# A change to a kernel

A Trainium2 kernel in raw Bass. Each change is traced through the code before it is run; then its result is given, and at the end why.

## The inputs

From the reference program:

~~~python
kernel_name = 'mk_adaln_d4_jaxref_r8_7a2975'
~~~

The reference program's inputs, by name, type and shape:

~~~text
L0_attn_x: float32 [8, 256, 128]
L0_attn_W_qkv: float32 [128, 384]
L0_attn_b_qkv: float32 [384]
L0_attn_W_out: float32 [128, 128]
L0_attn_b_out: float32 [128]
L0_ffn_norm1_w: float32 [128]
L0_ffn_norm2_w: float32 [128]
L0_ffn_Wq: float32 [128, 128]
L0_ffn_Wdkv: float32 [64, 128]
L0_ffn_Wuk: float32 [128, 64]
L0_ffn_Wuv: float32 [128, 64]
L0_ffn_Wo: float32 [128, 128]
L0_ffn_ln_g: float32 [64]
L0_ffn_ln_b: float32 [64]
L0_ffn_gate_w: float32 [4, 128]
L0_ffn_gate_b: float32 [4]
L0_ffn_W1: float32 [4, 512, 128]
L0_ffn_b1: float32 [4, 512]
L0_ffn_W2: float32 [4, 128, 512]
L0_ffn_b2: float32 [4, 128]
L0_c: float32 [8, 128]
L0_wmod: float32 [128, 768]
L1_attn_Wq: float32 [128, 128]
L1_attn_bq: float32 [128]
L1_attn_Wk: float32 [128, 128]
L1_attn_bk: float32 [128]
L1_attn_Wv: float32 [128, 128]
L1_attn_bv: float32 [128]
L1_attn_Wo: float32 [128, 128]
L1_attn_bo: float32 [128]
L1_attn_entropy_ema: float32 [16]
L1_attn_entropy_threshold: float32 [16]
L1_ffn_router_w: float32 [32, 128]
L1_ffn_router_bias: float32 [32]
L1_ffn_gate_w: float32 [32, 128, 128]
L1_ffn_up_w: float32 [32, 128, 128]
L1_ffn_down_w: float32 [32, 128, 128]
L1_ffn_sgate_w: float32 [512, 128]
L1_ffn_sup_w: float32 [512, 128]
L1_ffn_sdown_w: float32 [128, 512]
L1_c: float32 [8, 128]
L1_wmod: float32 [128, 768]
L2_attn_wq: float32 [128, 128]
L2_attn_bq: float32 [128]
L2_attn_wk: float32 [128, 128]
L2_attn_bk: float32 [128]
L2_attn_wv: float32 [128, 128]
L2_attn_bv: float32 [128]
L2_attn_wo: float32 [128, 128]
L2_attn_bo: float32 [128]
L2_ffn_proj: float32 [128, 16]
L2_ffn_C1: float32 [16, 64]
L2_ffn_Win1: float32 [129, 64]
L2_ffn_Wout1: float32 [512, 64]
L2_ffn_C2: float32 [16, 64]
L2_ffn_Win2: float32 [513, 64]
L2_ffn_Wout2: float32 [128, 64]
L2_c: float32 [8, 128]
L2_wmod: float32 [128, 768]
L3_attn_ln_gamma: float32 [128]
L3_attn_ln_beta: float32 [128]
L3_attn_w_qkv: float32 [128, 3072]
L3_attn_w_out: float32 [1024, 128]
L3_ffn_gate_w: float32 [1, 128, 8]
L3_ffn_experts: float32 [8, 128, 128]
L3_c: float32 [8, 128]
L3_wmod: float32 [128, 768]
~~~

## The kernel

This version passes the check below. Parts that the changes do not touch are left out, as marked.

~~~python
import numpy as np
from contextlib import ExitStack
import concourse.bass as bass
from concourse import mybir
F32 = mybir.dt.float32
BF16 = mybir.dt.bfloat16
F16 = mybir.dt.float16
I32 = mybir.dt.int32
U32 = mybir.dt.uint32
ALU = mybir.AluOpType
ACT = mybir.ActivationFunctionType
AX = mybir.AxisListType
P = 128
B, S, D = 8, 256, 128
# ... lines 15 to 24 left out
HD3 = 64
NG3 = H // 2
E0, C0 = 4, 4
E1, TOP1, SH1 = 32, 4, 4
EA = E1 + SH1
TILES1 = 96
PER_GROUP = 4
GROUPS1 = TILES1 // PER_GROUP
RING1 = 3
SHARED1 = SH1 * B // 2
PICKS1 = B * T * TOP1
DOWN_AT = 3 * D + 2 * E1 + 2 * EA * P
E2, R2, O2 = 16, 64, 4
E3 = 8
M3 = S // E3
ROUNDS3 = 8
LN_EPS, RMS_EPS = 1e-5, 1e-6
CLIP3 = 1e-6
MASKED = -1e30
SEARCH_LO = -2.0 ** -6
SEARCH_SPAN = 1.0 + 2.0 ** -5
# ... lines 46 to 52 stand in the diff
GROUP_WORDS = 4 * S // 2
QUADS = H // 4
QUICK_STEPS = 3
PSEUDO = 64.0
DAMPED = 0.85
# ... lines 58 to 64 stand in the diff
PASSES = {**dict.fromkeys(PHASES, B), "l1_ffn": PAIRS, "l2_ffn": PAIRS, "l3_ffn": 1, "l3_out": PAIRS}
ONCE = dict.fromkeys(PHASES, 1)
ATTN = [("wmod", 3 * D), ("wq", D), ("wk", D), ("wv", D), ("bq", 1), ("bk", 1),
        ("bv", D), ("wo", D), ("bo", D)]
ROPE = [("cosq", S), ("sinq", S), ("cosk", S), ("sink", S)]
COLUMNS = {
    "l0_attn": ATTN,
    "l0_ffn": [("wmod", 3 * D), ("n1", D), ("n2", D), ("wq", D), ("wqr", D), ("wdkv", 64),
               ("lng", 64), ("lnb", 64), ("wuk", D), ("wukr", D), ("wuv", D), ("wo", D),
               ("gate", E0), ("gateb", E0), ("w1", E0 * C0 * P), ("b1", E0 * C0), ("w2", E0 * C0 * D), ("b2", E0 * D)] + ROPE,
    "l1_attn": ATTN + [("ema", H), ("thr", H)],
    "l1_ffn": [("wmod", 3 * D), ("router", E1), ("routerb", E1), ("gate", EA * P), ("up", EA * P), ("down", EA * D)],
    "l2_attn": ATTN,
    "l2_ffn": [("wmod", 3 * D), ("proj", E2), ("c12", 2 * R2), ("win1", R2), ("win1b", 1),
               ("wout1", O2 * P), ("win2", O2 * P), ("win2b", 1), ("wout2", D)],
    "l3_attn": [("wmod", 3 * D), ("gamma", D), ("beta", D), ("wqk", NG3 * 4 * P), ("wv", H * HD3), ("wo", NG3 * D)] + ROPE,
    "l3_ffn": [("wmod", 3 * D), ("gate", E3), ("experts", E3 * D)],
}
CONSTS = [("ident", P),
          ("first", E0), ("order8", LEFT), ("karange", E2), ("kinv", E2), ("expert1", 1)]
def offsets(cols):
# ... lines 86 to 91 left out
    def __init__(self, sem, per, passes=PASSES, before=0):
        self.sem, self.per = sem, per
        self.base = {}
        total = before
        for ph in PHASES:
# ... lines 97 to 121 left out
ROUNDS = GROUP // COL_GROUPS
# ... lines 123 to 135 left out
    def __init__(self, sem, per, first=0):
        self.sem, self.per, self.first = sem, per, first
    def __call__(self, m, n):
        return (m - self.first) * self.per + n
def adaln_program(nc, x_in, c_in, const_in, ali_in, weights_in, out):
    ctx = ExitStack()
    with ctx:
# ... lines 143 to 163 left out
        def W(ph, name, rows=P):
# ... lines 165 to 207 left out
        big = sb("big", [P, ROWS1, S])
        small = [sb(f"small{i}", [P, T * E1]) for i in range(10)]
        hid = sb("hid", [P, 2, C0, T * P])
        keep, aim, low, mid, neg_mid, above, counts = (
            sb(n, [P, ROWS1]) for n in ("keep", "aim", "low", "mid", "neg_mid", "above", "counts"))
        mid_p = sb("mid_p", [P, ROWS1])
        start_half = sb("start_half", [P, ROWS1])
# ... lines 215 to 217 left out
        part, enough = (small[7][:, i * ROWS1:(i + 1) * ROWS1] for i in range(2))
        largest = small[8][:].rearrange("p (j e) -> p j e", e=LEFT)
        left, short = (small[9][:, i * ROWS1:(i + 1) * ROWS1] for i in range(2))
# ... lines 221 to 299 left out
        colsum = sb("colsum", [P, B, E3])
# ... lines 301 to 374 left out
        past = tail1[:, 6144:6400].rearrange("p (j e) -> p j e", e=LEFT)
        z_of, z_slope = tail1[:, 6400:6432], tail1[:, 6432:6464]
        same_head, in_head = tail1[:, 6464:6592], tail1[:, 6592:6608]
        gates1 = flat(probs[:])[:, 0:B * D]
        k_tokens = flat(probs[:])[:, 1024:1282].rearrange("p (t n) -> p t n", t=T)
        gram, k_sums = flat(probs[:])[:, 1282:1410], flat(probs[:])[:, 1410:1426]
        spread_q = nb[:].rearrange("p t d -> p (t d)")
        guesses = [flat(hb[:])[:, 64 * i:64 * (i + 1)].rearrange("p (u j) -> p u j", u=2) for i in range(3)]
        mean1, var1 = flat(hb[:])[:, 192:224], flat(hb[:])[:, 224:256]
        start_arg, start_step = neg_mid, mid
        sums_of = lambda b: colmax[:, ROWS1 * (b % 4):ROWS1 * (b % 4 + 1)].rearrange("p (h t) -> p h t", t=T)
        shift1, scale1 = (colsum[:].rearrange("p b e -> p (b e)")[:, i * B:(i + 1) * B] for i in range(2))
        tokens1 = O[:, 0, 0:T * D].rearrange("p (t d) -> p t d", t=T)
        kept_sum = O[:, 0, T * D:T * D + H * T].rearrange("p (t h) -> p t h", t=T)
        ones_at = lambda b: slice((HD + 1) * H * (b % 4), (HD + 1) * H * (b % 4 + 1))
        values_of = lambda b, t: V[:, t, ones_at(b)]
        minus_two = silu_b[:, 0:P // 2].bitcast(BF16)
        weighed_quad = V[:, 0, 576:576 + S]
        early_heads = 3 * H // 4
        weighed_at = ((slice(0, early_heads), pb[1][:, S:S + T * early_heads * (HD + 1)]),
                      (slice(early_heads, H), pb[1][:, 0:T * (H - early_heads) * (HD + 1)]))
        first_rows = front_n[:].rearrange("p t d -> p (t d)")
        tried_first = [first_rows[:, 64 * i:64 * (i + 1)].rearrange("p (u j) -> p u j", u=2) for i in range(2)]
        first_gain, first_base, first_side = (first_rows[:, 128 + ROWS1 * i:128 + ROWS1 * (i + 1)] for i in range(3))
# ... lines 399 to 405 stand in the diff
        keep_room = [gate_sign[:, H * i:H * (i + 1)] for i in range(5)]
        front_bank = lambda b: pb[0] if b else pb[6]
        guess_bank = lambda b: pb[5] if b else pb[6]
        feat_of = lambda b: next_feat[:] if b else front_n[:].rearrange("p t d -> p (t d)")
        every = dict.fromkeys(PHASES, 1)
        attn = ("l1_attn", "l3_attn")
        heads = dict.fromkeys(attn, H)
        n_turn = {"l1_attn": 1}
        pairs = {"l1_attn": H, "l3_attn": NG3}
        n_proj = {"l1_attn": 2, "l3_attn": 2 * NQ3}
        n_qkv = n_proj
        x_loaded, c_loaded, const_loaded, silu_done, masks_ready, stored = map(
            once, ("x_loaded", "c_loaded", "const_loaded", "silu_done", "masks_ready", "stored"))
        fixed_ready = once("fixed_ready")
        loaded = [once(f"weights_loaded_{ph}") for ph in WEIGHED]
        pass_done = signal("pass_done", **every)
        wide = ("l1_ffn", "l2_ffn", "l3_ffn")
        wide_step = once("wide_step")
        wide_silu = wide_signal("wide_silu", l1_ffn=1, l2_ffn=1)
        wide_mod = wide_signal("wide_mod", l1_ffn=2, l2_ffn=2, l3_ffn=1)
        n_wide_norm = {"l1_ffn": 3, "l2_ffn": 3, "l3_ffn": B}
# ... lines 427 to 446 left out
        probs_ready = signal("probs_ready", **heads)
# ... lines 448 to 498 left out
        keep_count = once("keep_count")
# ... lines 500 to 510 left out
        mid_ready = signal("mid_ready", l1_attn=QUICK_STEPS)
        counts_act = signal("counts_act", l1_attn=QUICK_STEPS)
# ... lines 513 to 527 left out
        sink_max, sink_next, sink_sum = map(once, ("sink_max", "sink_next", "sink_sum"))
        sink_step = keep_count
# ... lines 530 to 563 left out
        def stack_half(queue, u, sides):
            for i in sides:
                for slot, of in enumerate(SLOTS):
                    to = slice(64 * i + HD * slot, 64 * i + HD * slot + HD)
                    at = slice((2 * i + u) * HD * HALF, (2 * i + u + 1) * HD * HALF)
                    queue.dma_start(stack[to, u * HALF:(u + 1) * HALF], pair(at, *of)).then_inc(stacked[u].sem, 16)
        def expand_half(queue, m, u, sides=range(HPG)):
            for i in sides:
                for slot, of in enumerate(SLOTS):
                    to = slice(64 * i + HD * slot, 64 * i + HD * slot + HD)
                    at = slice((2 * i + u) * HD * HALF, (2 * i + u + 1) * HD * HALF)
# ... lines 575 to 591 left out
        def rows_of(h):
            return slice(64 * (h % 2), 64 * (h % 2) + STACK_ROWS), h // 2
# ... lines 594 to 609 left out
        def _(sp):
            sp.dma_start(x[:], x_in.rearrange("b (t p) d -> p (b t) d", p=P)).then_inc(x_loaded, 16)
            def load(i):
                n = DOWN_AT if WEIGHED[i] == "l1_ffn" else places[WEIGHED[i]][1]
                if WEIGHED[i] == "l0_ffn":
                    at, n_bias = places["l0_ffn"][0]["b2"]
                    end = at + n_bias
                    sp.dma_start(region[1][:, 0:at], weights_in["l0_ffn"][:, 0:at]).then_inc(loaded[i], 16)
                    sp.dma_start(region[1][:, end:n], weights_in["l0_ffn"][:, end:n]).then_inc(loaded[i], 16)
                    sp.dma_start(region[1][:, at:end], weights_in["l0_ffn"][0:1, at:end].to_broadcast([P, n_bias])).then_inc(loaded[i], 16)
# ... lines 620 to 702 left out
        def _(pool):
# ... lines 704 to 725 left out
            def wide_root(ph, g):
                (first, end), (_, _, var_w, rstd_w) = FRONT_GROUPS[g], front_room(ph)
                at = slice(T * first, T * end)
# ... lines 729 to 746 left out
            def early_root(b, ph="l3_ffn"):
                at = slice(T * b, T * b + T)
# ... lines 749 to 779 left out
            def link(ins):
                linked[0] += 1
                ins.then_inc(link_pool, 1)
                pool.wait_ge(link_pool, linked[0])
# ... lines 784 to 800 left out
            def split_qk(m):
                part = lambda r: pair_of(m, slice(0, P), r, r)
# ... lines 803 to 884 left out
                        front_root(1)
                        guess(0)
            def front_root(b, ph="l1_attn"):
                pool.wait_ge(front_var.sem, front_var(ph, b, 1))
                mean = moments[:, :, 0]
                link(nc.gpsimd.tensor_tensor(rstd[:], var[:], minus_half[:, 0:T], ALU.pow))
                link(nc.gpsimd.tensor_tensor(mean, mean, rstd[:], ALU.mult))
                nc.gpsimd.tensor_scalar(mean, mean, -1.0, None, ALU.mult).then_inc(front_rstd.sem, 1)
            def split_l1(b, ph="l1_attn"):
                part_of = lambda r: pair(slice(0, P), r, r)
                pool.wait_ge(qkv_ready.sem, qkv_ready(ph, b, 1))
                for half_in_place in stacked:
                    pool.wait_ge(half_in_place.sem, half_in_place(ph, b, 0))
                link(nc.gpsimd.tensor_copy(part_of(0), compact))
                link(nc.gpsimd.tensor_tensor(rest, compact, part_of(0), ALU.subtract))
                link(nc.gpsimd.tensor_copy(part_of(1), rest))
                nc.gpsimd.tensor_tensor(part_of(2), rest, part_of(1), ALU.subtract).then_inc(parts_ready.sem, 1)
                pool.wait_ge(parts_ready.sem, parts_ready(ph, b, 1))
            def quantiles():
                u, w, up, wp, ua, wa, power = (v[:, 0:H] for v in pows)
                spread_out = lambda v: v.rearrange("p (h t) -> p h t", t=T)
# ... lines 906 to 912 stand in the diff
                link(nc.gpsimd.tensor_tensor(wa, w, power, ALU.pow))
                link(nc.gpsimd.memset(power, TUKEY_B - 1.0))
                link(nc.gpsimd.tensor_tensor(up, u, power, ALU.pow))
                link(nc.gpsimd.tensor_tensor(wp, w, power, ALU.pow))
                link(nc.gpsimd.tensor_tensor(ua, ua, wa, ALU.subtract))
                link(nc.gpsimd.tensor_tensor(up, up, wp, ALU.add))
                link(nc.gpsimd.tensor_scalar(spread_out(z_of), all_tokens(ua), TUKEY_A, None, ALU.mult))
                link(nc.gpsimd.tensor_scalar(spread_out(z_slope), all_tokens(up), TUKEY_A * TUKEY_B * PSEUDO / S, None, ALU.mult))
            def guess(b, ph="l1_attn"):
                value, step = guesses[b % 3][:, 0, :], guesses[b % 3][:, 1, :]
                pool.wait_ge(guess_taken.sem, guess_taken(ph, b, 3))
                link(nc.gpsimd.tensor_tensor(var1, var1, start_half[:], ALU.pow))
                link(nc.gpsimd.tensor_tensor(step, var1, z_slope, ALU.mult))
                link(nc.gpsimd.tensor_tensor(value, var1, z_of, ALU.mult))
                nc.gpsimd.tensor_tensor(value, value, mean1, ALU.add).then_inc(guess_ready.sem, 1)
                pool.wait_ge(guess_ready.sem, guess_ready(ph, b, 1))
            def ask_start(b, ph="l1_attn"):
                pool.wait_ge(max_ready.sem, max_ready(ph, b, H))
                value = guesses[b % 3][:, 0, :]
                link(nc.gpsimd.tensor_tensor(start_arg[:], value, nmax[:].rearrange("p h t -> p (h t)"), ALU.add))
# ... lines 933 to 938 stand in the diff
                link(nc.gpsimd.tensor_tensor(first_gain, start_step[:], per_count, ALU.mult))
                link(nc.gpsimd.tensor_tensor(first_base, first_gain, aim_below, ALU.mult))
                nc.gpsimd.tensor_tensor(first_base, first_base, first, ALU.add).then_inc(ends_ready.sem, 1)
                pool.wait_ge(ends_ready.sem, ends_ready(ph, b, 1))
            def first_ends(b, ph="l1_attn"):
                at = b % 2
                pool.wait_ge(mid_ready.sem, mid_ready(ph, b, 1))
                first, below = tried_first[at][:, 0, :], tried_first[at][:, 1, :]
                link(nc.gpsimd.tensor_tensor(over[at][:, 0, :], first_side, start_step[:], ALU.mult))
                link(nc.gpsimd.tensor_tensor(over[at][:, 0, :], over[at][:, 0, :], first, ALU.add))
                link(nc.gpsimd.tensor_tensor(under[at][:, 0, :], over[at][:, 0, :], start_step[:], ALU.subtract))
                link(nc.gpsimd.tensor_tensor(under[at][:, 1, :], below, under_below, ALU.subtract))
                link(nc.gpsimd.tensor_tensor(under[at][:, 1, :], under[at][:, 1, :], first_side, ALU.mult))
                link(nc.gpsimd.tensor_tensor(under[at][:, 1, :], under[at][:, 1, :], under_below, ALU.add))
                link(nc.gpsimd.tensor_tensor(over[at][:, 1, :], over_below, below, ALU.subtract))
                link(nc.gpsimd.tensor_tensor(over[at][:, 1, :], over[at][:, 1, :], first_side, ALU.mult))
                nc.gpsimd.tensor_tensor(over[at][:, 1, :], over[at][:, 1, :], below, ALU.add).then_inc(ends_ready.sem, 1)
                pool.wait_ge(ends_ready.sem, ends_ready(ph, b, 2))
            def candidates(b, g, ph="l1_attn"):
                if g < CANDS:
                    pool.wait_ge(kept_ready.sem, kept_ready(ph, b, g // 2 + 1))
# ... lines 960 to 962 left out
                for two in (slice(0, 2), slice(2, 4)):
# ... lines 964 to 999 left out
            def l1_attn(ph="l1_attn"):
                split_l1(1)
                ask_start(0)
                for n in range(-1, B):
# ... lines 1004 to 1021 left out
                    if now(n + 1):
                        pool.wait_ge(mid_ready.sem, mid_ready(ph, n + 1, 2))
# ... lines 1024 to 1057 left out
        def _(pe):
# ... lines 1059 to 1113 left out
            def mask_diagonal(diagonal, hidden, n):
                w, groups = MASK_WIDTH, P // MASK_WIDTH
                for i in range(HPG):
                    for g in range(groups):
                        at, r = slice(w * g, w * g + w), (g + groups // HPG * i) % groups
                        of = slice(w * r, w * r + w)
# ... lines 1120 to 1450 left out
            def l1_scores(b, h, ph="l1_attn"):
                rows_h, g = slice(64 * (h % HPG), 64 * (h % HPG) + HD * len(SLOTS)), h // HPG
# ... lines 1453 to 1456 left out
                if n >= 3:
                    pe.wait_ge(probs_ready.sem, probs_ready(ph, b, h - 2))
# ... lines 1459 to 1462 left out
            def l1_turn_probs(b, h, ph="l1_attn"):
# ... lines 1464 to 1469 left out
                for t in range(T):
                    for k in range(T):
                        at = slice(t * S + k * P, t * S + (k + 1) * P)
                        keys = slice(k * P, (k + 1) * P)
# ... lines 1474 to 1476 left out
            def l1_weigh(b, h, ph="l1_attn"):
# ... lines 1478 to 1482 left out
                wide, part = HD + 1, slice(32 * (h % 4), 32 * (h % 4) + HD + 1)
# ... lines 1484 to 1624 left out
            def shared_rise(s, ph="l1_ffn"):
# ... lines 1626 to 1628 left out
                cols = slice((E1 + c) * P, (E1 + c + 1) * P)
# ... lines 1630 to 1799 left out
            def l3_scores(q, ph="l3_attn"):
                b, g = of3(q)
                pe.wait_ge(qkv_ready.sem, qkv_ready(ph, b, 2 * g + 2))
                if q:
                    pe.wait_ge(probs_ready.sem, probs_ready(ph, 0, 4 * q))
                for t in range(T):
                    for u in range(2):
                        for i in range(4):
                            of = slice(32 * i, 32 * (i + 1))
# ... lines 1809 to 1874 left out
            def l3_attn(ph="l3_attn"):
                for p in range(-1, N3 + 3):
# ... lines 1877 to 1893 left out
                    if p == N3:
                        pe.wait_ge(probs_ready.sem, probs_ready(ph, 0, 4 * N3))
# ... lines 1896 to 1992 left out
        def _(dve):
            V_ = nc.vector
            count = [0]
            def step(ins):
                count[0] += 1
                ins.then_inc(dve_step.sem, 1)
# ... lines 1999 to 2004 left out
            def front_step_of(ins):
                front_count[0] += 1
                ins.then_inc(front_step.sem, 1)
# ... lines 2008 to 2046 left out
            def front_end(ph, b):
                assert front_count[0] == FRONT_STEPS[ph], f"NSTEPS front {ph} {front_count[0]}"
            wide_count = [0]
            def wide_step_of(ins):
                wide_count[0] += 1
                ins.then_inc(wide_step, 1)
            def wide_settle():
                dve.wait_ge(wide_step, wide_count[0])
            def wide_stats_of(ph, g):
                (first, end), (stats_w, moments_w, var_w, _) = FRONT_GROUPS[g], front_room(ph)
                dve.wait_ge(pass_done.sem, pass_done(PHASES[PHASES.index(ph) - 1], end - 1, 2))
                for j in range(T * first, T * end):
# ... lines 2059 to 2061 left out
                for j in range(T * first, T * end):
                    wide_step_of(V_.bn_aggr(moments_w[:, j, :], stats_w[:, j, :]))
                wide_settle()
                at = slice(T * first, T * end)
                V_.tensor_scalar(var_w[:, at], moments_w[:, at, 1], LN_EPS, None, ALU.add).then_inc(wide_var_ready.sem, 1)
            def wide_norm_of(ph, g):
                (first, end), (_, moments_w, _, rstd_w) = FRONT_GROUPS[g], front_room(ph)
                dve.wait_ge(wide_rstd_ready.sem, wide_rstd_ready(ph, 0, g + 1))
                for j in range(T * first, T * end):
# ... lines 2071 to 2092 left out
            def each(row):
# ... lines 2094 to 2105 left out
            def split_step(ph, b, n):
# ... lines 2107 to 2110 left out
                part = pair(slice(0, P), n // 2, n // 2)
# ... lines 2112 to 2138 left out
            def link(ins):
                linked[0] += 1
                ins.then_inc(link_dve, 1)
# ... lines 2142 to 2167 left out
            def norm_ffn(m):
# ... lines 2169 to 2175 left out
                at = slice(m % B * D, (m % B + 1) * D)
# ... lines 2177 to 2240 left out
                link(V_.tensor_tensor(order, order, both(C("first")), ALU.mult))
# ... lines 2242 to 2351 left out
            def tokens_piped(m):
                dve.wait_ge(back_psum.sem, back_psum(m, 1))
                back = pb[7][:].rearrange("p (x c) -> p x c", c=PV_COLS)[:, :, 0:ROUNDS * (HD + 1)].rearrange("p x (i d) -> p x i d", d=HD + 1)
                each = rinv_n.rearrange("p (x i) -> p x i", i=ROUNDS)
                link(V_.reciprocal(each, back[:, :, :, HD]))
                linkup()
                for i in range(ROUNDS):
                    to = o_tokens.rearrange("p (x i a d) -> p x i a d", i=ROUNDS, a=COL_GROUPS, d=HD)[:, :, i]
                    of = back[:, :, i, 0:HD].rearrange("p (x a) d -> p x a d", a=COL_GROUPS)
                    by = each[:, :, i].rearrange("p (x a) -> p x a", a=COL_GROUPS)
# ... lines 2362 to 2462 left out
                            post_norm(m - 1)
                        if k == 5 and there(4) and is_ffn(m + 4):
                            norm_ffn(m + 4)
                    if m == 2 * B - 1 and ph == "l0_attn":
                        l1_stats(0)
                        l1_spread_silu()
                        l1_keep_counts()
                    if there(-1) and is_ffn(m - 1):
                        pick_expert(m - 1)
                        if m == 2 * B:
                            l1_stats(1)
                        for e in range(E0):
                            if e < 2:
                                add_bias(m - 1, 2 * e)
                                add_bias(m - 1, 2 * e + 1)
                            add_expert(m - 1, e)
                            if m == 2 * B and e < 3:
                                (l1_gram, l1_spread, l1_guess)[e](0)
                if ph == "l0_attn":
                    l1_take_values(0)
                    finish_ffn(2 * B - 1)
# ... lines 2484 to 2489 stand in the diff
                    dve.wait_ge(half_in_place.sem, half_in_place(2 * B, 0))
                n = [0]
                def then(ins):
                    n[0] += 1
                    ins.then_inc(keep_count, 1)
                    dve.wait_ge(keep_count, n[0])
                then(V_.memset(V[:, :, 0:4 * H * (HD + 1)], 1.0))
                then(V_.memset(k_tokens[:, :, P:P + 1], 1.0))
                for i in range(HPG):
                    then(V_.tensor_reduce(in_head.rearrange("p (u a i) -> p u a i", u=2, i=HPG)[:, :, :, i],
                                          C("ident").rearrange("p (i u d a) -> p i u a d", i=HPG, u=2, a=HALF)[:, i], AX.X, ALU.add))
                for i in range(HPG):
                    for u in range(2):
                        of = in_head.rearrange("p (u a i) -> p u a i", u=2, i=HPG)[:, u, :, i]
                        then(V_.tensor_copy(same_head.rearrange("p (i u d a) -> p i u d a", i=HPG, u=2, a=HALF)[:, i, u],
                                            of.unsqueeze(1).to_broadcast([P, HD, HALF])))
                dve.wait_ge(answered.sem, answered(ph, 0, 1))
                then(V_.tensor_scalar(e, e, 1.0, None, ALU.add))
                then(V_.reciprocal(q, e))
                then(V_.tensor_scalar(q, q, 0.9, 0.1, ALU.mult, ALU.add))
                then(V_.tensor_scalar(q, q, -1.0, 1.0, ALU.mult, ALU.add))
                then(V_.tensor_scalar(q, q, float(S), None, ALU.mult))
                then(V_.tensor_copy(keep_i[:], q))
                then(V_.tensor_copy(f, keep_i[:]))
                then(V_.tensor_tensor(kf, f, q, ALU.is_gt))
                then(V_.tensor_tensor(f, f, kf, ALU.subtract))
# ... lines 2516 to 2527 stand in the diff
                assert n[0] == KEEP_STEPS, f"KEEP {n[0]}"
            def bisect(ph, b):
                dve.wait_ge(probsT_psum.sem, probsT_psum(ph, b, 0))
                dve.wait_ge(cand_ready.sem, cand_ready(ph, b, CANDS))
                raised = [0]
                def then(ins, it):
                    raised[0] += 1
                    ins.then_inc(bisect_step.sem, 1)
                    dve.wait_ge(bisect_step.sem, bisect_step(ph, b, raised[0]) + it * BISECT_RAISES)
                link(V_.memset(low[:], SEARCH_LO))
                link(V_.memset(width[:], SEARCH_SPAN / 2))
                link(V_.memset(mid_p[:], SEARCH_LO + SEARCH_SPAN / 2))
                linkup()
                with dve.Fori(0, SEARCH_STEPS) as it:
                    for j in range(ROWS1):
                        last = V_.tensor_scalar(bisect_flags[j], row_of(b, j), mid_p[:, j:j + 1], 0.0, ALU.is_gt, ALU.add,
                                                accum_out=counts[:, j:j + 1])
                    then(last, it)
                    then(V_.tensor_tensor(above[:], counts[:], keep[:], ALU.is_ge), it)
                    then(V_.scalar_tensor_tensor(low[:], above[:], width[:, 0:1], low[:], ALU.mult, ALU.add), it)
                    then(V_.tensor_scalar(width[:], width[:], 0.5, None, ALU.mult), it)
                    then(V_.tensor_scalar(mid_p[:], low[:], width[:, 0:1], None, ALU.add), it)
                assert raised[0] == BISECT_RAISES, f"BISECT {raised[0]}"
# ... lines 2551 to 2556 left out
                for g in range(GROUPS):
# ... lines 2558 to 2564 left out
                    link(V_.tensor_tensor(counts[:, 4 * g:4 * g + 4], keep[:, 4 * g:4 * g + 4], counts[:, 4 * g:4 * g + 4], ALU.subtract))
# ... lines 2566 to 2622 left out
                dve.wait_ge(guess_taken.sem, guess_taken(ph, b, 2))
                by_row_of = lambda v: v.rearrange("p (h t) -> p t h", t=T)
                link(V_.tensor_tensor(part, mean1, mean1, ALU.mult))
                linkup()
                link(V_.scalar_tensor_tensor(by_row_of(var1), guess_bank(b)[:, S + 2 * H:S + 4 * H].rearrange("p (t h) -> p t h", t=T), 1.0 / S,
                                             by_row_of(part), ALU.mult, ALU.subtract))
                linkup()
                V_.tensor_scalar(var1, var1, 1e-12, None, ALU.max).then_inc(guess_taken.sem, 1)
            def l1_take_values(b, ph="l1_attn"):
                dve.wait_ge(proj_psum.sem, proj_psum(ph, b, 2))
                V_.tensor_tensor(V[:, :, ones_at(b)].rearrange("p t (h d) -> p t h d", h=H)[:, :, :, 0:HD],
                                 guess_bank(b)[:, 0:T * D].rearrange("p (t h d) -> p t h d", t=T, h=H),
                                 W(ph, "bv").rearrange("p (h d) -> p h d", h=H).unsqueeze(1).to_broadcast([P, T, H, HD]), ALU.add).then_inc(qkv_ready.sem, 1)
            def l1_max(b, h, ph="l1_attn"):
                n = b * H + h
                dve.wait_ge(scores_psum.sem, scores_psum(ph, b, h + 1))
                if b and h == 0:
                    dve.wait_ge(probs_ready.sem, probs_ready(ph, b - 1, H))
                    dve.wait_ge(start_asked.sem, start_asked(ph, b - 1, 1))
                V_.tensor_reduce(nmax[:, h, :], tiles(pb[2 + n % 3]), AX.X, ALU.max, negate=True).then_inc(max_ready.sem, 1)
            def count_below(b, it, ph="l1_attn"):
# ... lines 2644 to 2653 stand in the diff
                                          accum_out=at[:, 1, j:j + 1]))
            def first_move(b, ph="l1_attn"):
                dve.wait_ge(counts_act.sem, counts_act(ph, b, 1))
                dve.wait_ge(ends_ready.sem, ends_ready(ph, b, 1))
                linkup()
                link(V_.tensor_tensor(first_side, tried_first[b % 2][:, 1, :], keep_below, ALU.is_lt))
                link(V_.tensor_tensor(part, tried_first[b % 2][:, 1, :], first_gain, ALU.mult))
                linkup()
                V_.tensor_tensor(tried[b % 2][:, 0, :], first_base, part, ALU.subtract).then_inc(mid_ready.sem, 1)
            def narrow(b, it, ph="l1_attn"):
                at = b % 2
                dve.wait_ge(counts_act.sem, counts_act(ph, b, it + 1))
                if it == 1:
                    dve.wait_ge(ends_ready.sem, ends_ready(ph, b, 2))
                linkup()
                link(V_.tensor_tensor(enough, tried[at][:, 1, :], keep_below, ALU.is_lt))
                link(V_.tensor_tensor(short, tried[at][:, 1, :], keep_below, ALU.is_ge))
                linkup()
                link(V_.memset(gap[:], 0.0))
                two = [P, 2, ROWS1]
                link(V_.copy_predicated(under[at], enough.bitcast(I32).unsqueeze(1).to_broadcast(two), tried[at]))
                link(V_.copy_predicated(over[at], short.bitcast(I32).unsqueeze(1).to_broadcast(two), tried[at]))
                linkup()
            def between(b):
                at = b % 2
                link(V_.tensor_tensor(apart, over[at], under[at], ALU.subtract))
                link(V_.tensor_tensor(part, aim_below, under[at][:, 1, :], ALU.subtract))
# ... lines 2681 to 2688 left out
            def second_move(b, ph="l1_attn"):
                narrow(b, 1)
                between(b).then_inc(mid_ready.sem, 1)
            def settle_on(b, ph="l1_attn"):
                at = b % 2
                narrow(b, QUICK_STEPS - 1)
                link(between(b))
                link(V_.tensor_tensor(short, aim_below, over[at][:, 1, :], ALU.subtract))
# ... lines 2697 to 2699 left out
                link(V_.tensor_tensor(short, short, window_below, ALU.is_le))
                linkup()
                link(V_.memset(gap[:], 0.0))
                V_.copy_predicated(tried[at][:, 0, :], short.bitcast(I32), over[at][:, 0, :]).then_inc(mid_ready.sem, 1)
            def count_kept(b, first, end, ph="l1_attn"):
                at = b % 2
                if first == 0:
                    dve.wait_ge(mid_ready.sem, mid_ready(ph, b, QUICK_STEPS))
                    dve.wait_ge(cand_ready.sem, cand_ready(ph, b, 0))
                for j in range(first, end):
# ... lines 2710 to 2718 left out
            def doubt(b, ph="l1_attn"):
# ... lines 2720 to 2722 left out
                link(V_.scalar_tensor_tensor(left, tried[at][:, 1, :], -float(S), keep[:], ALU.add, ALU.add))
                linkup()
                link(V_.scalar_tensor_tensor(short, left, -float(LEFT), left, ALU.add, ALU.mult))
# ... lines 2726 to 2733 left out
            def settle_doubt(b, ph="l1_attn"):
                found = dve.value_load(doubts_i[:], min_val=0, max_val=P * ROWS1)
# ... lines 2736 to 2742 left out
                V_.tensor_tensor(past, C("order8").unsqueeze(1).to_broadcast([P, ROWS1, LEFT]),
                                 left.unsqueeze(2).to_broadcast([P, ROWS1, LEFT]), ALU.is_ge).then_inc(over_ready.sem, 1)
# ... lines 2745 to 2803 left out
            def l1_attn(ph="l1_attn"):
# ... lines 2805 to 2814 left out
                for n in range(-1, B):
# ... lines 2816 to 2864 left out
                    if now(n + 2):
                        l1_max(n + 2, 5)
                    if now(n):
                        mark(n, 4)
                        largest_of(n, 6)
                        mark(n, 5)
                    if now(n + 2):
                        l1_max(n + 2, 6)
                    if now(n + 3):
                        l1_gram(n + 3)
                    if now(n):
                        largest_of(n, 7)
                    if now(n + 2):
                        l1_max(n + 2, 7)
                        l1_max(n + 2, 8)
                    if now(n):
                        all_but_past(n, 6)
                    if now(n + 3):
                        l1_spread(n + 3)
                    if now(n):
                        mark(n, 6)
# ... lines 2886 to 2891 stand in the diff
                    if now(n + 1):
                        count_kept(n + 1, 0, 8)
                    if now(n + 2):
                        l1_max(n + 2, 11)
                        l1_max(n + 2, 12)
                    if now(n + 1):
                        count_kept(n + 1, 8, 16)
                    if now(n + 2):
                        l1_max(n + 2, 13)
                        l1_max(n + 2, 14)
                        l1_max(n + 2, 15)
                    if now(n + 1):
                        count_kept(n + 1, 16, 24)
                        count_kept(n + 1, 24, 32)
                    if now(n + 3):
                        l1_guess(n + 3)
                    if now(n + 1):
                        doubt(n + 1)
                wide_stats_of("l1_ffn", 0)
                wide_stats_of("l1_ffn", 1)
                wide_norm_of("l1_ffn", 0)
# ... lines 2913 to 2915 left out
            def l1_front(ph="l1_ffn"):
# ... lines 2917 to 2930 left out
                wide_step_of(V_.tensor_tensor(score, of_expert(pb[1][:]), each(W(ph, "routerb")), ALU.add))
# ... lines 2932 to 2937 left out
            def l1_route():
# ... lines 2939 to 2956 left out
                wide_step_of(V_.tensor_scalar(one, one, -1.0, float(TOP1), ALU.mult, ALU.add))
# ... lines 2958 to 2978 left out
            def l1_slots(ph="l1_ffn"):
# ... lines 2980 to 2998 left out
                wide_step_of(V_.tensor_scalar(tile_base, tile_base, float(P), 1.0, ALU.mult, ALU.add))
# ... lines 3000 to 3002 left out
                V_.tensor_scalar(expert_of_row, expert_of_row, float(E1 - 1), float(P), ALU.min, ALU.mult).then_inc(asked.sem, 1)
# ... lines 3004 to 3026 left out
                for q in range(4):
                    of_quarter = slice(q * quarter, (q + 1) * quarter)
                    in_half = slice(q % 2 * quarter, (q % 2 + 1) * quarter)
# ... lines 3030 to 3075 left out
            def combine(b, halves_of=(0, 1), ph="l1_ffn"):
                at = slice(T * b, T * (b + 1))
# ... lines 3078 to 3107 left out
            def end_pair(ph, p):
# ... lines 3109 to 3112 left out
                assert count[0] == DVE_STEPS[ph], f"NSTEPS main {ph} {count[0]}"
# ... lines 3114 to 3194 left out
            def l2_ranks(h, ph="l2_ffn"):
                for u in (2 * h, 2 * h + 1):
                    dve.wait_ge(answered.sem, answered(ph, 0, 5 + u + h))
                    dve.wait_ge(ranks_psum.sem, ranks_psum(ph, 0, (1 + u, 5 + u)[h]))
                    two = slice(2 * u, 2 * u + 2)
# ... lines 3200 to 3268 left out
            def l3_reciprocal(q, w, ph="l3_attn"):
                b, g = of3(q)
                at = 4 * g + 2 * w
                dve.wait_ge(probs_ready.sem, probs_ready(ph, b, at + 2))
# ... lines 3273 to 3291 left out
            def early_stats(b, ph="l3_ffn"):
                dve.wait_ge(pass_done.sem, pass_done("l3_attn", b, 2))
                at = slice(T * b, T * b + T)
# ... lines 3295 to 3347 left out
                    if there(p + 1):
                        l3_rope(p + 1, 1)
                    if ahead and g == 1:
                        l3_norm(ph, b + 1)
                        front_end(ph, b + 1)
                    if there(p):
                        l3_max(4 * p + 3)
                        l3_reciprocal(p, 0)
                    if b >= 1 and g == 2:
                        l3_end(b - 1)
                    if ahead and g == 0:
                        front_modulate(ph, b + 1)
                    if p == N3 + 1:
                        early_modulation()
                    if g == 3 and b + 2 < B:
                        front_row(ph, b + 2)
            def l3_ffn(ph="l3_ffn"):
                early_norm(B - 1)
                dve.wait_ge(wide_logits.sem, wide_logits(ph, 0, 1))
                V_.tensor_scalar(routes[:].rearrange("p t b e -> p b t e"), pb[1][:, 0:N16 * E3].rearrange("p (b t e) -> p b t e", b=B, t=T),
                                 CLIP3, None, ALU.max).then_inc(routes_ready, 1)
                wide_settle()
                V_.memset(gap[:], 0.0).then_inc(pass_done.sem, 1)
            def l3_route():
                n = [KEEP_STEPS]
                def then(ins):
                    n[0] += 1
                    ins.then_inc(sink_step, 1)
                    dve.wait_ge(sink_step, n[0])
                over_t = lambda v: v.unsqueeze(1).to_broadcast([P, T, v.shape[1]])
                cols_of = lambda v, c: v[:, :, N_CHAIN3 * E3 * c:N_CHAIN3 * E3 * (c + 1)]
                cols = routes[:].rearrange("p t b e -> p t (b e)")
                rows = routes[:].rearrange("p t b e -> p (t b) e")
                cs = colsum[:].rearrange("p b e -> p (b e)")
                over_e = lambda v: v.unsqueeze(2).to_broadcast([P, T * B, E3])
                twice_of = twice.rearrange("p (t u n) -> p t u n", t=T, u=2)
                best_of = best[:].rearrange("p (t b) -> p t b", t=T).unsqueeze(3).to_broadcast([P, T, B, E3])
                dve.wait_ge(routes_ready, 1)
                dve.wait_ge(sink_max, 1)
                then(V_.tensor_tensor(cs, colmax[:, 0:B * E3], colmax[:, B * E3:], ALU.max))
                then(V_.reciprocal(colmax[:, 0:B * E3], cs))
                for c in range(CHAINS3):
                    V_.tensor_tensor(cols_of(cols, c), cols_of(cols, c), over_t(colmax[:, N_CHAIN3 * E3 * c:N_CHAIN3 * E3 * (c + 1)]), ALU.mult).then_inc(sink_next, 1)
                for r in range(ROUNDS3):
                    if r == 0:
                        then(V_.memset(single_room, MASKED))
                    if r == 1:
                        then(V_.memset(side_rank, -2.0 * E3))
                    if r == 2:
# ... lines 3397 to 3418 left out
                sides = (slice(0, R), slice(R, 2 * R))
# ... lines 3420 to 3437 left out
                then(V_.tensor_scalar(scaled_rank, gate, -float(E3), side_rank, ALU.mult, ALU.add))
# ... lines 3439 to 3507 left out
        def _(act):
# ... lines 3509 to 3646 left out
            def l1_exps(b, h, ph="l1_attn"):
# ... lines 3648 to 3654 left out
                last.then_inc(probs_ready.sem, 1)
# ... lines 3656 to 3665 left out
            def l1_take_normed(b, ph="l1_attn"):
                act.wait_ge(front_turned.sem, front_turned(ph, b, 1))
                if b:
                    act.wait_ge(proj_psum.sem, proj_psum(ph, b - 1, 2))
                else:
                    act.wait_ge(mod_taken, MODS[ph] + 1)
                nc.scalar.activation(feat_of(b), front_bank(b)[:, 0:S], ACT.Identity, bias=shift1[:, b:b + 1], scale=scale1[:, b:b + 1]).then_inc(front_feat.sem, 1)
            def l1_take_keys(b, ph="l1_attn"):
                act.wait_ge(guess_psum.sem, guess_psum(ph, b, 1))
                nc.scalar.activation(k_tokens[:, :, 0:P], tiles(guess_bank(b)[:, 0:T * P]), ACT.Copy).then_inc(keys_taken.sem, 1)
            def l1_take_out(b, ph="l1_attn"):
                act.wait_ge(turned.sem, turned(ph, b, 1))
                nc.scalar.activation(feat[:], pb[5][:, 0:T * P], ACT.Copy).then_inc(feat_ready.sem, 1)
            def l1_start(b, ph="l1_attn"):
                act.wait_ge(start_asked.sem, start_asked(ph, b, 1))
                nc.scalar.activation(tried_first[b % 2][:, 0, :], start_arg[:], ACT.Exp).then_inc(start_ready.sem, 1)
            signed = [0]
            def l1_count(b, it, first, end, ph="l1_attn"):
                at = (tried if it else tried_first)[b % 2]
                if it:
                    act.wait_ge(mid_ready.sem, mid_ready(ph, b, it))
# ... lines 3687 to 3693 stand in the diff
                    nc.scalar.activation(signs[signed[0] % len(signs)], row_of(b, j), ACT.Sign, bias=at[:, 0, j:j + 1], scale=-1.0,
                                         accum_out=at[:, 1, j:j + 1]).then_inc(sign_done, 1)
                if end == ROWS1:
                    act.wait_ge(sign_done, signed[0])
                    act.sem_inc(counts_act.sem, 1)
            def l1_take_probs(b, h, ph="l1_attn"):
                act.wait_ge(probsT_psum.sem, probsT_psum(ph, b, h + 1))
                if b * H + h >= 2:
                    act.wait_ge(pv_done.sem, pv_done(ph, b, h - 1))
                nc.scalar.activation(probsT[:, h % 2, :], pb[6 + h % 2][:], ACT.Relu).then_inc(probsT_ready.sem, 1)
            def l1_take_quad(b, q, ph="l1_attn"):
                act.wait_ge(pv_done.sem, pv_done(ph, b, 4 * q + 4))
                nc.scalar.activation(weighed_quad, pb[1][:, 0:S], ACT.Copy).then_inc(side_taken.sem, 1)
            def l1_attn(ph="l1_attn"):
                l1_take_normed(1)
                for h in range(H):
                    l1_exps(0, h)
                l1_take_keys(1)
                l1_start(0)
                l1_count(0, 0, ROWS_DVE, 20)
                for n in range(-1, B):
# ... lines 3715 to 3718 left out
                    if now(n + 1):
                        l1_count(n + 1, 0, 21, ROWS1)
# ... lines 3721 to 3728 left out
                    if now(n + 1):
                        l1_count(n + 1, 1, ROWS_DVE, 15)
# ... lines 3731 to 3742 left out
                    if now(n + 1):
                        l1_count(n + 1, 1, 28, ROWS1)
# ... lines 3745 to 3756 left out
                    if now(n + 1):
                        l1_count(n + 1, 2, ROWS_DVE, 16)
# ... lines 3759 to 3771 left out
                    if now(n + 1):
                        l1_count(n + 1, 2, 25, ROWS1)
# ... lines 3774 to 3793 left out
                    if now(n + 2):
                        l1_start(n + 2)
                        l1_count(n + 2, 0, ROWS_DVE, 10)
# ... lines 3797 to 3871 left out
            def l2_front(ph="l2_ffn"):
                wide_front(ph)
                for h in range(2):
                    at = slice(h * N16 // 2, (h + 1) * N16 // 2)
# ... lines 3876 to 3891 left out
            def l3_exps(h, ph="l3_attn"):
# ... lines 3893 to 3899 left out
                last.then_inc(probs_ready.sem, 1)
# ... lines 3901 to 3966 left out
def shape_constants():
    out = {"ident": np.eye(P)}
    row = np.arange(P)
    out["first"] = np.tile(np.arange(E0, 0, -1.0), (P, 1))
    out["order8"] = np.tile(np.arange(LEFT), (P, 1))
# ... lines 3972 to 4054 left out
    for i, ph in enumerate(WEIGHED):
# ... lines 4056 to 4062 left out
def side_by_side(cols, parts):
    at, n = offsets(cols)
    out = np.zeros((P, n), np.float32)
    for name, (first, width) in at.items():
        part = parts[name]
        assert part.shape[1] == width, (name, part.shape, width)
# ... lines 4069 to 4079 left out
    for ph in WEIGHED:
# ... lines 4081 to 4087 left out
~~~

## The check

Each version is built for the chip and then run in the instruction-level simulator with its race detector on. The run must end, and the outputs must be finite and agree with the reference within bounds. A version can fail by a data race, a semaphore race, a deadlock, NaN or inf, wrong values, a read of memory that it has not written, or a refusal by the build. The simulator fills memory that was never written with NaN and refuses most reads of bytes that still belong to an earlier tile.

## Change 1, to the kernel above

~~~diff
--- before.py
+++ after.py
@@ -46,7 +46,7 @@
 SEARCH_STEPS = 24
 LAST_STEP = SEARCH_SPAN * 2.0 ** -SEARCH_STEPS
 ROWS1 = H * T
-ROWS_DVE = 6
+ROWS_DVE, ROWS_FIRST = 6, 14
 GROUPS = ROWS1 // 4
 CANDS = 4
 BIT_GROUPS = GROUPS + 2
@@ -58,7 +58,7 @@
 TUKEY_A, TUKEY_B = 4.91, 0.14
 LEFT = 8
 BISECT_RAISES = 5
-KEEP_STEPS = 32
+KEEP_STEPS, RESPLIT_STEPS = 32, 10
 PHASES = ["l0_attn", "l0_ffn", "l1_attn", "l1_ffn", "l2_attn", "l2_ffn", "l3_attn", "l3_ffn", "l3_out"]
 WEIGHED = PHASES[:-1]
 PAIRS = B // 2
@@ -399,7 +399,8 @@
         routes_flat, masks_flat = (v[:].rearrange("p t b e -> p (t b e)") for v in (routes, masks3))
         keep_below, aim_below, under_below, over_below = (routes_flat[:, ROWS1 * i:ROWS1 * (i + 1)] for i in range(4))
         window_below, per_count = (masks_flat[:, ROWS1 * i:ROWS1 * (i + 1)] for i in range(2))
-        by_engine = ((slice(0, ROWS_DVE), 1.0), (slice(ROWS_DVE, ROWS1), 2.0))
+        rows_dve = lambda b: ROWS_DVE if b else ROWS_FIRST
+        by_engine = lambda b: ((slice(0, rows_dve(b)), 1.0), (slice(rows_dve(b), ROWS1), 2.0))
         silu1 = tail1[:, 0:B * P].rearrange("p (b n) -> p b n", b=B)
         mag1, two1 = (v.rearrange("p c n -> p (c n)") for v in cands[0:2])
         pows = [v[:, 32 * i:32 * (i + 1)] for v in (gate_b, next_gate_b) for i in range(4)][0:7]
@@ -906,7 +907,7 @@
                 all_tokens = lambda v: v.unsqueeze(2).to_broadcast([P, H, T])
                 link(nc.gpsimd.memset(power, TUKEY_B))
                 link(nc.gpsimd.memset(start_half[:], 0.5))
-                for of, each in by_engine:
+                for of, each in by_engine(0):
                     link(nc.gpsimd.memset(per_count[:, of], DAMPED / (PSEUDO * each)))
                 pool.wait_ge(keep_count, KEEP_STEPS)
                 link(nc.gpsimd.tensor_tensor(ua, u, power, ALU.pow))
@@ -933,6 +934,10 @@
                 nc.gpsimd.tensor_scalar(start_arg[:], start_arg[:], 0.0, None, ALU.min).then_inc(start_asked.sem, 1)
             def start_ends(b, ph="l1_attn"):
                 step = guesses[b % 3][:, 1, :]
+                if b == 1:
+                    for of, each in by_engine(b):
+                        link(nc.gpsimd.memset(per_count[:, of], DAMPED / (PSEUDO * each)))
+                    pool.wait_ge(keep_count, KEEP_STEPS + RESPLIT_STEPS)
                 pool.wait_ge(start_ready.sem, start_ready(ph, b, 1))
                 first = tried_first[b % 2][:, 0, :]
                 link(nc.gpsimd.tensor_tensor(start_step[:], first, step, ALU.mult))
@@ -2484,6 +2489,22 @@
             def l1_ask_sigmoid(ph="l1_attn"):
                 dve.wait_ge(loaded[2], 16)
                 V_.tensor_tensor(keep_room[0], W(ph, "ema"), W(ph, "thr"), ALU.subtract).then_inc(asked.sem, 1)
+            def split_rows(b, then):
+                for of, each in by_engine(b):
+                    then(V_.tensor_scalar(keep_below[:, of], keep[:, of], -each, float(S), ALU.mult, ALU.add))
+                    then(V_.tensor_scalar(aim_below[:, of], aim[:, of], -each, float(S), ALU.mult, ALU.add))
+                    then(V_.tensor_scalar(under_below[:, of], aim_below[:, of], -each * PSEUDO, None, ALU.add))
+                    then(V_.tensor_scalar(over_below[:, of], aim_below[:, of], each * PSEUDO, None, ALU.add))
+                    then(V_.memset(window_below[:, of], each * each * ((LEFT / 2) ** 2 + 0.3)))
+            def resplit_rows():
+                dve.wait_ge(mid_ready.sem, mid_ready("l1_attn", 0, QUICK_STEPS))
+                n = [KEEP_STEPS]
+                def then(ins):
+                    n[0] += 1
+                    ins.then_inc(keep_count, 1)
+                    dve.wait_ge(keep_count, n[0])
+                split_rows(1, then)
+                assert n[0] == KEEP_STEPS + RESPLIT_STEPS, f"RESPLIT {n[0]}"
             def l1_keep_counts(ph="l1_attn"):
                 z, e, q, f, kf = keep_room
                 for half_in_place in stack_in:
@@ -2516,12 +2537,7 @@
                 then(V_.tensor_scalar(f, f, 1.0, None, ALU.max))
                 then(V_.tensor_copy(keep[:].rearrange("p (h t) -> p h t", t=T), f.unsqueeze(2).to_broadcast([P, H, T])))
                 then(V_.tensor_scalar(aim[:], keep[:], -LEFT / 2, None, ALU.add))
-                for of, each in by_engine:
-                    then(V_.tensor_scalar(keep_below[:, of], keep[:, of], -each, float(S), ALU.mult, ALU.add))
-                    then(V_.tensor_scalar(aim_below[:, of], aim[:, of], -each, float(S), ALU.mult, ALU.add))
-                    then(V_.tensor_scalar(under_below[:, of], aim_below[:, of], -each * PSEUDO, None, ALU.add))
-                    then(V_.tensor_scalar(over_below[:, of], aim_below[:, of], each * PSEUDO, None, ALU.add))
-                    then(V_.memset(window_below[:, of], each * each * ((LEFT / 2) ** 2 + 0.3)))
+                split_rows(0, then)
                 aim_of = aim[:].rearrange("p (h t) -> p h t", t=T)[:, :, 0]
                 then(V_.tensor_scalar(pows[1][:, 0:H], aim_of, 1.0 / S, 0.5 / S, ALU.mult, ALU.max))
                 then(V_.tensor_scalar(pows[0][:, 0:H], pows[1][:, 0:H], -1.0, 1.0, ALU.mult, ALU.add))
@@ -2644,10 +2660,10 @@
                 at = (tried if it else tried_first)[b % 2]
                 if it == 0:
                     dve.wait_ge(start_ready.sem, start_ready(ph, b, 1))
-                    dve.wait_ge(probs_ready.sem, probs_ready(ph, b, (ROWS_DVE + 1) // 2))
+                    dve.wait_ge(probs_ready.sem, probs_ready(ph, b, (rows_dve(b) + 1) // 2))
                 else:
                     dve.wait_ge(mid_ready.sem, mid_ready(ph, b, it))
-                for j in range(ROWS_DVE):
+                for j in range(rows_dve(b)):
                     if j >= len(flags):
                         dve.wait_ge(link_dve, linked[0] + 1 - len(flags))
                     link(V_.tensor_scalar(flags[j % len(flags)], row_of(b, j), at[:, 0, j:j + 1], 0.0, ALU.is_le, ALU.add,
@@ -2886,6 +2902,8 @@
                         mark(n, 7)
                     if now(n + 1):
                         settle_on(n + 1)
+                    if n + 1 == 0:
+                        resplit_rows()
                     if now(n + 2):
                         l1_max(n + 2, 9)
                         l1_max(n + 2, 10)
@@ -3687,7 +3705,7 @@
                 else:
                     act.wait_ge(start_ready.sem, start_ready(ph, b, 1))
                     act.wait_ge(probs_ready.sem, probs_ready(ph, b, (end - 1) // T + 1))
-                for j in range(first, end):
+                for j in range(max(first, rows_dve(b)), end):
                     signed[0] += 1
                     if signed[0] > len(signs):
                         act.wait_ge(sign_done, signed[0] - len(signs))
~~~

### Trace

1. Hunks in order.
 - Constants: `ROWS_DVE, ROWS_FIRST = 6, 14`; `KEEP_STEPS, RESPLIT_STEPS = 32, 10`.
 - `by_engine` becomes a function of b, through `rows_dve(b)`: 14 for b = 0, 6 otherwise.
 - `quantiles` (Pool): `per_count` filled by `by_engine(0)`.
 - `start_ends` (Pool): at b == 1 refills `per_count` and waits `keep_count >= 42`.
 - New `split_rows`, `resplit_rows` (DVE): rewrite `keep_below`, `aim_below`, `under_below`, `over_below`, `window_below`; increments `keep_count` 33 to 42.
 - `l1_keep_counts`: calls `split_rows(0, then)`.
 - `count_below` (DVE): wait and range by `rows_dve(b)`.
 - DVE `l1_attn`: `resplit_rows()` after `settle_on(0)`.
 - `l1_count` (ACT): range starts at `max(first, rows_dve(b))`.

2. Steps counted. `split_rows` makes five `then` calls for each of two slices, so 10. In `l1_keep_counts` the same 10 are made as before, so its total stays 32 and the assert holds. `resplit_rows` starts at n = 32, ends at 42, and its assert `KEEP_STEPS + RESPLIT_STEPS` holds. Each `then` waits for its own value, so the read of `aim_below` by the `under_below` write follows its writer.

3. Is `keep_count` used elsewhere with a fixed base? `sink_step = keep_count`, and `l3_route` has `n = [KEEP_STEPS]` with `then` doing `n[0] += 1; ins.then_inc(sink_step, 1); dve.wait_ge(sink_step, n[0])`. `keep_count = once("keep_count")` is one semaphore for the program; the alias is the same object. After the change it stands at 42 when `l3_route` starts. The diff leaves `n = [KEEP_STEPS]`, that is 32, in `l3_route`.

4. Follow that. First `then` in `l3_route`: `V_.tensor_tensor(cs, ...)` raises the semaphore from 42 to 43, and the wait is for >= 33. It passes at once, with 42 already there. So the next instruction, `then(V_.reciprocal(colmax[:, 0:B * E3], cs))`, issues without waiting for `cs`. It reads all of `cs`, just written by the previous DVE instruction. The Trainium skill's VectorE page says the DRAIN does not make a same-engine read-after-write safe and that a semaphore is needed. All `then` waits in `l3_route` lag by 10: wait k needs 32 + k, reached after step k − 10, so the wait orders nothing nearby. The reciprocal also writes `colmax[:, 0:B*E3]`, which the first instruction reads. The following `cols_of` multiplies read `colmax[...]` just written by the reciprocal, whose wait of 34 is also already met.

5. Could something in between rescue it? Between the two first `then` calls in the printed text nothing stands: the `then` line for `cs` is directly followed by the reciprocal line. Could the semaphore be cleared in between, or `n` base be reset? `once` semaphores are held without a per-phase base, and the old code's `n = [KEEP_STEPS]` shows that the count carries on from 32 without a clear. A clear would have made the base 0. So with the change the count enters at 42. Every phase's `l1_attn` runs before `l3_ffn`, and `resplit_rows` runs once, at n + 1 == 0 (n = −1).

6. Is there perhaps another waiter on `sink_step`, with a constant? Lines 3397 to 3437 and the Pool parts are left out in part; any such wait with a base of 32 would also be early. That need not be settled; the printed pair is enough. Does an early wait show as a data race or as a semaphore race? The semaphore has increments from one engine (DVE), in queue order; the wait for 33 is met by increment 33, done long before in `resplit_rows`. No different increments can meet it by chance: value 33 is settled. What stays unordered is the write and read of `cs` by two DVE instructions. That is a data race under the race detector.

7. Earlier places, since an earlier failure would come first. `resplit_rows` writes `keep_below` and the others after `mid_ready(l1_attn, 0, 3)`, which is incremented by `copy_predicated` at the end of `settle_on(0)`. Readers on DVE before it include `narrow(0, 2)`, `between(0)`, `window_below` in `settle_on`; all precede that last instruction behind `linkup()` calls. Readers on Pool: `start_ends(0)` and `first_ends(0)` read `aim_below`, `under_below`, `over_below`; `first_ends` ends with `ends_ready(…, 2)`, awaited by DVE in `narrow(0, 1)`, before `settle_on(0)`. So Pool's reads are done.

8. Pool at b == 1: refill of `per_count`, read by `start_ends(0)`'s `first_gain` through `link`, which waits for each instruction. The memsets precede the wait, and they follow the linked read on the same queue. `start_ends(1)` then waits 42, after which `aim_below` is new. `first_move(1)` and `narrow(1, ...)` on DVE read after `resplit_rows`' own waits, if emitted later. Could the wait deadlock? DVE reaches 42 after `settle_on(0)`, which needs `counts_act(0, 3)` from ACT and `ends_ready(0, 2)` from Pool. Whether Pool's `first_ends(0)` precedes `start_ends(1)` in its queue lies in left-out lines; at n = −1 Pool waits `mid_ready(ph, 0, 2)` in the loop, while batch 1 belongs to `now(n + 2)`, so batch 0's ends plausibly come first.

9. ACT for b = 0: `l1_count(0, 0, 6, 20)` gives rows 14 to 19; then 21 to 32. Iteration 1: `l1_count(0, 1, 6, 15)` gives row 14 only; iteration 2: (6, 16) gives 14 and 15. All ranges are nonempty, and rows 0 to 13 go to DVE. For b = 1 onward `max(6, 6)` as before; `l1_count(n + 2, 0, 6, 10)` runs for b ≥ 1. `signed` counts stay consistent, being counted per instruction.

10. `count_below(0, 0)` waits `probs_ready` 7 heads: rows 0 to 13 belong to heads 0 to 6. ACT does `l1_exps(0, h)` for all h beforehand, so no cycle. Flag reuse keeps its `link_dve` wait. The scale of DVE rows (1.0) and ACT rows (2.0) follows `by_engine(b)`.

11. Weighing: the l1 part traces cleanly where printed. The certain fault is `l3_route` starting at `n = [KEEP_STEPS]` on a semaphore already at 42, so `reciprocal` reads `cs` unordered after its writer. On every schedule the wait is already met. The forecast is a data race on `cs` (and then `colmax`) in `l3_route`, with a small chance that the detector names it otherwise.

Verdict before the run: it fails with a data race (chance of passing: 4 in 100).

### Result

The version failed with a data race.

~~~text
RaceCondition: Single-core race (core 0)
READ(colsum) without proper synchronization with prior op WRITE(colsum) which is DVE instruction #3929, but this READ is only synchronized with DVE instructions through #3927.
Prior Instruction I-26359 : DVE TensorTensor wait:S[sink_max]>=1 out=[dt.float32@colsum_set:[[64, 128], [1, 64]]] in=[dt.float32@colmax_set:[[128, 128], [1, 64]], dt.float32@colmax_set+64:[[128, 128], [1, 64]]] op=AluOpType.max  update:S[keep_count]++1
Current Instruction I-26361 : DVE Reciprocal wait:S[keep_count]>=33 out=[dt.float32@colmax_set:[[128, 128], [1, 64]]] in=[dt.float32@colsum_set:[[64, 128], [1, 64]]]  update:S[keep_count]++1
~~~

## Trying a fix

Steps 3 and 4 found this fault. The Reciprocal's `S[keep_count]>=33` is the first wait of `l3_route`, met already by the count of 42, so only DVE #3927 is covered while #3929 writes `colsum`. The repair must start `l3_route` from 42.

~~~diff
--- before.py
+++ after.py
@@ -3388,5 +3388,5 @@
                 V_.memset(gap[:], 0.0).then_inc(pass_done.sem, 1)
             def l3_route():
-                n = [KEEP_STEPS]
+                n = [KEEP_STEPS + RESPLIT_STEPS]
                 def then(ins):
                     n[0] += 1
~~~

The first `then` of `l3_route` now raises `keep_count` from 42 to 43 and waits for 43, so the reciprocal follows the write of `cs`, and every later step is matched likewise. No instruction or semaphore is added. The risk left is an absolute count or assert on `sink_step` in left-out lines, or wrong values from the new row split, which the race stopped short of comparing. The race run already got past `l1_attn`, so a pass is likely. Chance of passing: 89 in 100.

The patched version passed the check.

The run confirms that starting `l3_route` from 42 removes the race, and that the split of batch 0 gives values within bounds; the patched version was not run on a chip. The patch cures the fault: each wait again names its own step's count. It gives up nothing of the change and adds no wait. Two phrases before the patch need correcting: the wait for 33 is the first `keep_count` wait of `l3_route`, after its waits on `routes_ready` and `sink_max`, and the message covers the DVE instructions through #3927, not #3927 alone. The printed lines show no second place to mend.

## Why change 1 failed

A wait orders a write only if its count cannot be reached without the increment of that write, or of an instruction ordered after it. Before the change the semaphore stood at 32 on entry to `l3_route`, so the first wait named its own writer's count.

The Trainium skill's VectorE page reports stale reads measured with no semaphore between two consecutive DVE operations, so a chip could read stale `cs` here; that was not run.

The trace in hindsight. The forecast was right, by the real cause. Steps 3 and 4 decided it. One phrase is wrong: step 9's "then 21 to 32" names a row 32 that does not exist, since the range that starts at 21 stops before `ROWS1`, so its last row is 31. The step does not mention row 20, which neither printed call of the first iteration covers for batch 0; it is likely counted in a left-out line. Step 8's order of `first_ends(0)` before `start_ends(1)` rested on left-out lines; the patched version keeps those lines and passed, so the check met no deadlock there. Step 6's doubt about other waits was not needed for the failure, and the patched version met no fault from one.

To carry over. When a change adds increments to a semaphore, look for every alias of it and every later count that starts from a constant, and recompute that base; a wait already met by earlier increments does not order the later write that it was meant for.
